# A change to a kernel

A Trainium2 kernel in raw Bass. Each change is traced through the code before it is run; then its result is given, and at the end why.

## The inputs

The reference program's inputs, by name, type and shape:

~~~text
L0_attn_x: float32 [8, 1024, 128]
L0_attn_w_wave: float32 [128, 24]
L0_attn_b_wave: float32 [24]
L0_attn_w_query: float32 [128, 128]
L0_attn_b_query: float32 [128]
L0_attn_key_weight: float32 [16]
L0_attn_w_se1: float32 [128, 32]
L0_attn_b_se1: float32 [32]
L0_attn_w_se2: float32 [32, 128]
L0_attn_b_se2: float32 [128]
L0_attn_w_out: float32 [128, 128]
L0_ffn_shared_w1: float32 [512, 128]
L0_ffn_shared_w2: float32 [128, 512]
L0_ffn_experts_w1: float32 [8, 512, 128]
L0_ffn_experts_w2: float32 [8, 128, 512]
L0_ffn_gate_w: float32 [8, 128]
~~~

## The kernel

This version passes the check below. Parts that the changes do not touch are left out, as marked.

~~~python
from contextlib import ExitStack
import concourse.bass as bass
from concourse import mybir
def build_program(nc, x, w_wave, b_wave, w_query, b_query, key_weight, w_se1, b_se1, w_se2, b_se2,
                  w_out, shared_w1, shared_w2, experts_w1, experts_w2, gate_w, out):
    F32, F32R, BF16 = mybir.dt.float32, mybir.dt.float32r, mybir.dt.bfloat16
    U32 = mybir.dt.uint32
    ALU = mybir.AluOpType
    ACT = mybir.ActivationFunctionType
    AX = mybir.AxisListType.X
    P = 128
    B, L, C = x.shape
    NT = L // P
    NH = w_wave.shape[1] // 3
    D = C // NH
    NW, NQ = w_wave.shape[1], w_query.shape[1]
    NP = NW + NQ
    MAXK = 16
    NK = MAXK + 1
    NE = experts_w1.shape[0]
    HID = experts_w1.shape[1]
    NHC = HID // P
    HALF = L // 2
    EPS = 1e-5
    LOW, HIGH = 264, 336
    MAGIC = float(3 * 2 ** 22)
    NU = 2 * (NE + 1)
    HB = P // 2
    NJ = L // HB
    def window(j):
        first, end = j * HB - LOW, j * HB + HIGH
        if first < 0:
            return 0, 0, 0, -(-end // P)
        if end > L:
            c = first // P
            return 0, c, c * P, NT - c
        copy = 1 if first % P == SHIFTS[1] else 2
        return copy, first // P, first, -(-(end - first) // P)
    SHIFTS = (0, (-LOW) % P, (HB - LOW) % P)
    SLOTS = [(j, i) for j in range(NJ) for i in range(window(j)[3])]
    SLOTS_BEFORE = [sum(window(k)[3] for k in range(j)) for j in range(NJ + 1)]
    NS = len(SLOTS)
    WMAX = P * max(window(j)[3] for j in range(NJ))
    MISS = -256.0
    UNITS_AFTER = (2, 2, 2, 2, 2, 2, 2, 1)
    NX, NWT = 2, 3
    ctx = ExitStack()
    with ctx:
        def sb(name, shape, dt=F32):
            return ctx.enter_context(nc.sbuf_tensor(name, shape, dt))
        def sem(name):
            return ctx.enter_context(nc.semaphore(name))
        ident = sb("ident", [P, P])
        ident_bf = sb("ident_bf", [P, P], BF16)
        rows = sb("rows", [P, L])
        half_ident = sb("half_ident", [P, HB])
# ... lines 57 to 65 left out
        se1_w = sb("se1_w", [P, C // 4])
# ... lines 67 to 70 left out
        gate_raw = sb("gate_raw", [NE, C])
        gate_wT = sb("gate_wT", [P, NE])
# ... lines 73 to 78 left out
        xnT = sb("xnT", [P, L])
# ... lines 80 to 95 left out
        slope_parts = sb("slope_parts", [P, 2, NT * NH], F32R)
# ... lines 97 to 115 left out
        slope_diag = sb("slope_diag", [P, 2, NH, HB], F32R)
# ... lines 117 to 135 left out
        se_tanh, se_lin = shared[0:C // 4, 0:L], shared[0:C // 4, L:2 * L]
        se_gate, out_tanh, attn = shared[:, 2 * L:3 * L], shared[:, 3 * L:4 * L], shared[:, 4 * L:5 * L]
        xn2 = shared[:, 5 * L:6 * L].rearrange("p (t c) -> p t c", t=NT)
        xn2T = shared[:, 6 * L:7 * L]
        next_xT = shared[:, 8 * L:9 * L]
        rdenom_wide = shared[:, 7 * L:8 * L].rearrange("p (n d) -> p n d", d=D)
        bank = [ctx.enter_context(nc.psum_tensor(f"bank{i}", [P, 512], F32)) for i in range(8)]
        turn = bank[0:NX]
        ahead_ps = bank[2]
        mixed = bank[3:5]
        misc = bank[4]
        up = bank[5:7]
        down = bank[7]
        NGW = 2 * (NE + 1)
        NG = 5 * NT
        NR = 2 * NT + NT * NH
        MAX_AT = 2 * NG + 2 * NR
        names = ("setup_consts setup_act setup_dve raw_loaded_even raw_loaded_odd small_loaded gate_turned "
                 "weights_turned weights_hi weights_free "
                 "x_loaded res_loaded var2_ready rstd2_ready var_ready rstd_ready xn_ready x_ready rows_moved xn_turned xnT_ready "
                 "proj_done proj_ready tanh_ready silu_ready wave_ready geometry geometry_twice "
                 "geometry_out params params_twice params_out max_ready max_rows_even max_rows_odd sums_ready "
                 "sums_exp sums_masked wide_ready candidates window_ready slopes_ready "
                 "first_candidates first_windows first_rows "
                 "exponents weights_ready mixed_slot gathered "
                 "rdenom_turned mix_ready se1_done se1_tanh se1_ready se2_done se2_tanh "
                 "gated out_done out_tanh_ready x1_ready xn2_ready xn2_turned xn2T_ready hi_ready lo_ready "
                 "logits_done logits_read gap_ready gap_tanh up_done silu_done down_done acc_done stored "
                 "dve_seq pool_seq").split()
        s = {n: sem(n) for n in names}
# ... lines 166 to 170 left out
            def __init__(self, eng, sem):
                self.eng, self.sem, self.n = eng, sem, 0
            def __call__(self, ins):
                self.n += 1
                ins.then_inc(self.sem, 1)
            def wait(self):
                self.eng.wait_ge(self.sem, self.n)
        def clear_semaphores():
            with nc.Block(no_gpsimd_drain=True) as block:
                @block.sync
                def _(sp):
                    for n in names[0::5]:
                        sp.sem_clear(s[n])
                @block.gpsimd
                def _(pool):
                    for n in names[1::5]:
                        pool.sem_clear(s[n])
                @block.scalar
                def _(act):
                    for n in names[2::5]:
                        act.sem_clear(s[n])
                @block.vector
                def _(dve):
                    for n in names[3::5]:
                        dve.sem_clear(s[n])
                @block.tensor
                def _(pe):
                    for n in names[4::5]:
                        pe.sem_clear(s[n])
        def setup():
            with nc.Block() as block:
                @block.sync
                def _(sp):
                    sp.dma_start(x_in[:], x_dram[:, 0:NT, :]).then_inc(s["x_loaded"], 16)
                    sp.wait_ge(s["x_loaded"], 16)
                @block.gpsimd
                def _(pool):
                    seq = Chain(pool, s["pool_seq"])
                    nc.gpsimd.memset(ident[:], 0.0)
                    seq(nc.gpsimd.memset(ident_bf[:], 0.0))
                    seq.wait()
                    for m in (ident, ident_bf):
                        nc.gpsimd.affine_select(out=m[:], in_=m[:], compare_op=ALU.not_equal, fill=1.0,
                                                base=0, pattern=[[-1, P]], channel_multiplier=1)
                    nc.gpsimd.memset(minus_half[:], -0.5)
                    iota = dict(allow_small_or_imprecise_dtypes=True)
                    nc.gpsimd.iota(rows[:], [[1, L]], base=0, channel_multiplier=0, **iota)
                    nc.gpsimd.iota(centers, [[P, NT]], base=0, channel_multiplier=1, **iota)
                    nc.gpsimd.iota(strides[:, 0:NK], [[1, NK]], base=0, channel_multiplier=0, **iota)
                    nc.gpsimd.iota(strides[:, NK:], [[-1, MAXK]], base=-1, channel_multiplier=0, **iota)
                    nc.gpsimd.iota(falling[:], [[-1, NK]], base=MAXK, channel_multiplier=0, **iota)
                    nc.gpsimd.iota(expert_ids[:], [[1, NE]], base=0, channel_multiplier=0,
                                   **iota).then_inc(s["setup_consts"], 1)
                @block.scalar
                def _(act):
                    small = [(w_proj[:, 0:NW], w_wave), (w_proj[:, NW:NP], w_query),
                             (bias_proj[:, 0:NW], b_wave.partition_broadcast(P)),
                             (bias_proj[:, NW:NP], b_query.partition_broadcast(P)),
                             (key_w[:, 0, :], key_weight.partition_broadcast(P)),
                             (se1_w[:], w_se1), (se2_w[:], w_se2),
                             (se1_b[:, 0:1], b_se1.rearrange("(p a) -> p a", a=1)),
                             (se2_b[:, 0:1], b_se2.rearrange("(p a) -> p a", a=1)),
                             (out_w[:], w_out), (gate_raw[:], gate_w)]
                    for dst, src in small:
                        act.dma_start(dst, src).then_inc(s["small_loaded"], 16)
                    act.wait_ge(s["gate_turned"], 1)
                    nc.scalar.activation(gate_wT[:], misc[:, 0:NE], ACT.Copy)
                @block.tensor
                def _(pe):
                    pe.wait_ge(s["setup_consts"], 1)
                    pe.wait_ge(s["small_loaded"], 16 * 11)
                    nc.tensor.transpose(misc[:, 0:NE], gate_raw[:], ident[0:NE, 0:NE]
                                        ).then_inc(s["gate_turned"], 1)
                @block.vector
                def _(dve):
                    dve.wait_ge(s["setup_consts"], 1)
                    for hf in range(2):
                        for i in range(2):
                            nc.vector.tensor_copy(pick[:, hf, i * HB:(i + 1) * HB], ident[:, hf * HB:(hf + 1) * HB])
                    nc.vector.tensor_tensor(half_ident[:], ident[:, 0:HB], ident[:, HB:P], ALU.add)
                    nc.vector.tensor_reduce(stats[:, 0, 0:2, 0:4], ident[:].rearrange(
                        "p (g q d) -> p q g d", q=2, d=D), AX, ALU.add).then_inc(s["dve_seq"], 1)
                    dve.wait_ge(s["dve_seq"], 1)
                    nc.vector.tensor_reduce(parity[:], stats[:, 0, 0:2, 0:4], AX, ALU.add)
                    for r in range(2):
                        for h in range(NH):
                            for i in range(2):
                                nc.vector.tensor_scalar(miss_diag[0:HB, r, h, i * HB:(i + 1) * HB],
                                                        ident[0:HB, 0:HB], MISS, None, ALU.mult)
                    for k in range(2):
                        nc.vector.tensor_scalar(miss[HB:HB + 2, k, :], rows[HB:HB + 2, 0:WMAX], 0.0, 1.0,
                                                ALU.mult, ALU.add)
                    dve.wait_ge(s["small_loaded"], 16 * 11)
                    for h in range(1, NH):
                        nc.vector.tensor_copy(key_w[:, h, :], key_w[:, 0, :])
                    nc.vector.tensor_scalar(se1_b[:, 1:2], se1_b[:, 0:1], 0.5, None, ALU.mult)
                    nc.vector.tensor_scalar(se2_b[:, 1:2], se2_b[:, 0:1], 0.5, None, ALU.mult)
                    nc.vector.tensor_scalar(out_w[:], out_w[:], 0.5, None, ALU.mult)
        def step(b, attention, ffn, ahead):
# ... lines 270 to 272 left out
            def ffn_units(n):
                for _ in range(n):
                    plan.extend(units.pop(0) if units else [])
            def begin(n):
                plan.extend([("exponent", n), ("exp", n)])
# ... lines 278 to 292 left out
            if attention:
                begun = 0
                for t in range(NT):
                    for n in range(SLOTS_BEFORE[2 * t], SLOTS_BEFORE[2 * t + 2]):
                        if n >= begun:
                            begin(n)
                            begun = n + 1
                        if n - NX >= SLOTS_BEFORE[2 * t]:
                            plan.append(("product", n - NX))
                        j, i = SLOTS[n]
                        if i == window(j)[3] - 1:
                            plan += behind[j]
                    last = SLOTS_BEFORE[2 * t + 2] - 1
                    count = UNITS_AFTER[t]
                    unit = units.pop(0) if units and count else []
                    plan += unit[0:1] + [("product", last - 1)] + unit[1:2] + [("product", last)]
                    if count > 1:
                        plan += unit[NHC:] + unit[2:NHC]
                        ffn_units(count - 2)
                        unit = units.pop(0) if units else []
                        plan += unit[0:NHC]
                    else:
                        plan += unit[2:NHC]
                    plan.append(("gather", t))
                    if t + 1 < NT:
                        for n in range(last + 1, last + 1 + NX):
                            begin(n)
                            begun = n + 1
                    plan += unit[NHC:]
                for k in range(5):
                    plan.append(("post", k))
                    if k < 4:
                        ffn_units(1)
# ... lines 326 to 337 left out
            def expert_of(m):
                return m // (NE + 1), (m - 1) % (NE + 1) if m % (NE + 1) else NE
            with nc.Block(no_gpsimd_drain=True) as block:
                @block.sync
                def _(sp):
                    def load_max_rows(t, done):
                        for part in range(2):
                            sp.dma_start(miss_diag[HB + part:HB + part + 1, t % 2].bitcast(F32),
                                         max_parts[t * NH:(t + 1) * NH, part, :].bitcast(F32)).then_inc(done, 16)
                    def store(hf):
                        sp.dma_start(out_dram[:, bass.ds((b - 1) * NT + hf * NT // 2, NT // 2), :],
                                     acc[:, hf * NT // 2:(hf + 1) * NT // 2]).then_inc(s["stored"], 16)
                    if attention:
                        sp.dma_start(x_res[:], x_dram[:, bass.ds(b * NT, NT), :]).then_inc(s["res_loaded"], 16)
                        for a in range(2):
                            r = SHIFTS[a + 1]
                            sp.dma_start(moved[0:P - r, a], xn[r:P, 0:NT - 1]).then_inc(s["rows_moved"], 16)
                            sp.dma_start(moved[P - r:P, a], xn[0:r, 1:NT]).then_inc(s["rows_moved"], 16)
                        if ahead:
                            sp.dma_start(x_in[:], x_dram[:, bass.ds((b + 1) % B * NT, NT), :]
                                         ).then_inc(s["x_loaded"], 16)
                        for t in range(2, NT):
                            sp.wait_ge(s["exponents"], SLOTS_BEFORE[2 * t - 2])
                            load_max_rows(t, max_rows[t % 2])
                    if ffn:
                        sp.wait_ge(s["acc_done"], NE + 1)
                        store(0)
                    if ahead:
                        sp.wait_ge(s["max_ready"], 1)
                        for t in range(2):
                            load_max_rows(t, s["first_rows"])
                    if ffn:
                        sp.wait_ge(s["acc_done"], 2 * (NE + 1))
                        store(1)
                        sp.wait_ge(s["stored"], 32)
                    if attention:
                        sp.wait_ge(max_rows[0], 16 * (NT - 2))
                        sp.wait_ge(max_rows[1], 16 * (NT - 2))
                        sp.wait_ge(s["rows_moved"], 64)
                        sp.wait_ge(s["res_loaded"], 16)
                    if ahead:
                        sp.wait_ge(s["first_rows"], 64)
                        if attention:
                            sp.wait_ge(s["x_loaded"], 16)
                @block.gpsimd
                def _(pool):
                    seq = Chain(pool, s["pool_seq"])
                    def reciprocal_root(a):
                        pool.wait_ge(s[("var_ready", "var2_ready")[a]], 1)
                        nc.gpsimd.tensor_tensor(rstd[:, a], var_eps[:, a], minus_half[:, a], ALU.pow
                                                ).then_inc(s[("rstd_ready", "rstd2_ready")[a]], 1)
                    def base(j, first=False):
                        _, _, lo, chunks = window(j)
                        w = chunks * P
                        k = j % 2
                        of = twice[:, k].rearrange("p (i t) -> p i t", t=NT)[:, :, j // 2:j // 2 + 1]
                        if first:
                            pool.wait_ge(s["geometry_out"], 1)
                            if attention:
                                pool.wait_ge(s["window_ready"], NJ - 2)
                        elif j >= 4:
                            pool.wait_ge(s["window_ready"], j - 3)
                        r = samp[:, k, 0:w]
                        seq(nc.gpsimd.tensor_scalar(r, rows[:, lo:lo + w], of[:, 3], of[:, 4], ALU.mult, ALU.add))
                        seq.wait()
                        nc.gpsimd.tensor_scalar(r, r, MAGIC, MAGIC - MAXK, ALU.add, ALU.max
                                                ).then_inc(s["first_candidates" if first else "candidates"], 1)
                    def terms(part):
                        a = part % 2
                        v = sums[:, a].rearrange("p (t h) k -> p t h k", t=NT)
                        if part < 2:
                            seq(nc.gpsimd.tensor_tensor(
                                v, (slope_s[:], slope_e)[a].unsqueeze(3).broadcast_to([P, NT, NH, NK]),
                                kept[:].unsqueeze(2).broadcast_to([P, NT, NH, NK]), ALU.mult))
                        elif part < 4:
                            seq.wait()
                            nc.gpsimd.tensor_tensor(
                                v, v, neg_max[:].unsqueeze(3).broadcast_to([P, NT, NH, NK]), ALU.add
                                ).then_inc(s["sums_ready"], 1)
                        else:
                            pool.wait_ge(s["sums_exp"], 1)
                            nc.gpsimd.tensor_tensor(
                                v, v, some[:].unsqueeze(2).broadcast_to([P, NT, NH, NK]), ALU.mult
                                ).then_inc(s["sums_masked"], 1)
                    for what, n in plan:
                        if what == "ffn norm" and n == 0:
                            reciprocal_root(1)
                        elif what == "ahead root":
                            reciprocal_root(0)
                        elif what == "ahead" and n == 11:
                            base(0, first=True)
                            base(1, first=True)
                        elif what == "base":
                            base(n)
                        elif what == "sums" and n != 4 and n != 7:
                            terms(n if n < 4 else n - 1)
                @block.scalar
                def _(act):
                    def copy(dst, src):
                        return nc.scalar.activation(dst, src, ACT.Copy)
                    def load_weights(batch):
                        for g in range(4 * batch, min(4 * batch + 4, NGW)):
                            e = g % (NE + 1)
                            w1, w2 = (experts_w1[e], experts_w2[e]) if e < NE else (shared_w1, shared_w2)
                            src = w1.rearrange("(k p) d -> p k d", p=P) if g <= NE else w2
                            dst = raw[:, g % 8, :]
                            if g <= NE:
                                dst = dst.rearrange("p (k d) -> p k d", d=C)
                            act.dma_start(dst, src).then_inc(raw_loaded[batch % 2], 16)
                    def keep_weights(g):
                        act.wait_ge(s["weights_turned"], g + 1)
                        e = g % (NE + 1)
                        dst = w1_hi[:, e, :] if g <= NE else w2T[:, e].rearrange("p k d -> p (k d)")
                        copy(dst, up[g % 2][:]).then_inc(s["weights_hi"], 1)
                        if g % 4 == 3:
                            load_weights(g // 4 + 2)
                    def ffn_head():
                        for i in range(2):
                            act.wait_ge(s["xn2_turned"], i + 1)
                            copy(xT_hi[:, i * HALF:(i + 1) * HALF], up[i][:]).then_inc(s["hi_ready"], 1)
                            copy(xn2T[:, i * HALF:(i + 1) * HALF], up[i][:]).then_inc(s["xn2T_ready"], 1)
                    def gap_tanh():
                        act.wait_ge(s["gap_ready"], 1)
                        nc.scalar.activation(gap[:], gap[:], ACT.Tanh, scale=0.5).then_inc(s["gap_tanh"], 1)
                    def prepare(part):
                        if part in (2, 3):
                            i = part - 2
                            act.wait_ge(s["xn_turned"], i + 1)
                            copy(next_xT[:, i * HALF:(i + 1) * HALF], ahead_ps[:]).then_inc(s["xnT_ready"], 1)
                        elif part == 7:
                            act.wait_ge(s["proj_ready"], 3)
# ... lines 469 to 483 left out
                    def exps(n):
                        act.wait_ge(s["exponents"], n + 1)
                        if n >= NWT:
                            act.wait_ge(s["mixed_slot"], n - NWT + 1)
                        nc.scalar.activation(weightT[:, n % NWT], turn[n % NX][:], ACT.Exp
                                             ).then_inc(s["weights_ready"], 1)
                    def sums_exp():
                        act.wait_ge(s["sums_ready"], 2)
                        flat = sums[:].rearrange("p a n k -> p (a n k)")
                        nc.scalar.activation(flat, flat, ACT.Exp).then_inc(s["sums_exp"], 1)
                    def unit(n):
                        m, k = n // NHC, n % NHC
                        if m >= 2 and k == 0:
                            act.wait_ge(s["down_done"], m - 1)
                        act.wait_ge(s["up_done"], n + 1)
                        nc.scalar.activation(hidden[:, m % 2, k, :], up[n % 2][:], ACT.Silu
                                             ).then_inc(s["silu_done"], 1)
                    def post(part):
                        for i in range(2):
                            half = slice(i * HALF, (i + 1) * HALF)
                            if part == 1:
                                act.wait_ge(s["se1_done"], i + 1)
                                nc.scalar.activation(se_tanh[:, half], mixed[i][0:C // 4, :], ACT.Tanh,
                                                     scale=0.5, bias=se1_b[:, 1:2]).then_inc(s["se1_tanh"], 1)
                            elif part == 2:
                                act.wait_ge(s["se2_done"], i + 1)
                                nc.scalar.activation(se_gate[:, half], turn[i][:], ACT.Tanh,
                                                     scale=0.5, bias=se2_b[:, 1:2]).then_inc(s["se2_tanh"], 1)
                            elif part == 3 + i:
# ... lines 513 to 536 left out
                def _(pe):
                    def turn_all(src, banks, signal):
                        for i, ps in enumerate(banks):
                            turn_four(lambda t: src(4 * i + t), ps, signal)
                    def turn_four(src, ps, signal):
                        for t in range(4):
                            ins = nc.tensor.transpose(ps[:, t * P:(t + 1) * P], src(t), ident[:])
                        ins.then_inc(s[signal], 1)
                    def turn_weights(g):
                        if g % 4 == 0:
                            pe.wait_ge(raw_loaded[g // 4 % 2], 16 * (4 * (g // 8) + min(4, NGW - g)))
                        if g >= 2:
                            pe.wait_ge(s["weights_hi"], g - 1)
                            pe.wait_ge(s["weights_free"], min(g - 1, NE + 1))
                        for k in range(NHC):
                            ins = nc.tensor.transpose(up[g % 2][:, k * P:(k + 1) * P],
                                                      raw[:, g % 8, k * P:(k + 1) * P], ident[:])
                        ins.then_inc(s["weights_turned"], 1)
                    def ffn_turn():
                        pe.wait_ge(s["xn2_ready"], 1)
                        turn_all(lambda t: xn2[:, t, :], up, "xn2_turned")
                    def ffn_logits():
                        pe.wait_ge(s["xn2T_ready"], 2)
                        for t in range(NT):
                            ins = nc.tensor.matmul(down[:, t * NE:(t + 1) * NE], xn2T[:, t * P:(t + 1) * P],
                                                   gate_wT[:], start=True, stop=True)
                        ins.then_inc(s["logits_done"], 1)
# ... lines 564 to 584 left out
                    def geometry_twice():
                        pe.wait_ge(s["geometry"], 1)
                        pe.wait_ge(s["proj_ready"], 3)
                        for hf in range(2):
                            ins = nc.tensor.matmul(ahead_ps[:, hf * NG:(hf + 1) * NG], pick[:, hf, :], token[:, 0:NG],
                                                   start=True, stop=True)
                        ins.then_inc(s["geometry_twice"], 1)
                    def params_twice():
                        pe.wait_ge(s["params"], 1)
                        pe.wait_ge(s["geometry_out"], 1)
                        for hf in range(2):
                            nc.tensor.matmul(ahead_ps[:, 2 * NG + hf * NR:2 * NG + (hf + 1) * NR], pick[:, hf, :],
                                             token[:, NG:NG + NR], start=True, stop=True)
                        nc.tensor.transpose(ahead_ps[0:NT * NH, MAX_AT:MAX_AT + P],
                                            neg_max[:].rearrange("p t h -> p (t h)"), ident[:]
                                            ).then_inc(s["params_twice"], 1)
                    def exponent(n):
                        j, i = SLOTS[n]
                        k = j % 2
                        if i == 0 and j >= 2:
                            pe.wait_ge(s["window_ready"], j - 1)
                            pe.wait_ge(s["slopes_ready"], j - 1)
                        if i == 0 and j >= 4:
                            pe.wait_ge(max_rows[j // 2 % 2], 32 * (j // 4))
                        if n >= NX:
                            pe.wait_ge(s["weights_ready"], n - NX + 1)
                        cols = slice(i * P, (i + 1) * P)
                        nc.tensor.matmul(turn[n % NX][:], dist[:, k, cols],
                                         slope_diag[:, k].rearrange("p h l -> p (h l)"), start=True, stop=False)
                        nc.tensor.matmul(turn[n % NX][:], miss[:, k, cols],
                                         miss_diag[:, j // 2 % 2, :, k * HB:(k + 1) * HB], start=False, stop=True
                                         ).then_inc(s["exponents"], 1)
                    def product(n):
                        j, i = SLOTS[n]
                        copy, c0, _, chunks = window(j)
                        pe.wait_ge(s["weights_ready"], n + 1)
                        if copy and i == 0:
                            pe.wait_ge(s["rows_moved"], 64)
                        if i == 0 and j >= 4:
                            pe.wait_ge(s["gathered"], j // 2 - 1)
                        rows_of = xn[:, c0 + i, :] if copy == 0 else moved[:, copy - 1, c0 + i, :]
                        for g in range(4):
                            ins = nc.tensor.matmul(mixed[j // 2 % 2][32 * g:32 * g + 32, j % 2 * P:(j % 2 + 1) * P],
                                                   rows_of[:, 32 * g:32 * g + 32], weightT[:, n % NWT, g * P:(g + 1) * P],
                                                   start=i == 0, stop=i == chunks - 1)
                        ins.then_inc(s["mixed_slot"], 1)
                    def unit_up(n):
                        m, k = n // NHC, n % NHC
                        hf, e = expert_of(m)
# ... lines 634 to 656 left out
                        ins.then_inc(s["down_done"], 1)
                    def post(part):
                        if part == 0:
                            pe.wait_ge(s["wide_ready"], 1)
                            pe.wait_ge(s["weights_ready"], NS)
                            turn_all(lambda t: rdenom_wide[:, t * NH:(t + 1) * NH, :].rearrange("p h d -> p (h d)"),
                                     turn, "rdenom_turned")
                            return
                        for i in range(2):
                            half = slice(i * HALF, (i + 1) * HALF)
                            if part == 1:
                                pe.wait_ge(s["mix_ready"], i + 1)
                                nc.tensor.matmul(mixed[i][0:C // 4, :], se1_w[:], xnT[:, half],
                                                 start=True, stop=True).then_inc(s["se1_done"], 1)
                            elif part == 2:
                                pe.wait_ge(s["se1_ready"], i + 1)
                                nc.tensor.matmul(turn[i][:], se2_w[:], se_lin[:, half],
                                                 start=True, stop=True).then_inc(s["se2_done"], 1)
                            elif part == 3 + i:
                                pe.wait_ge(s["gated"], i + 1)
# ... lines 677 to 701 left out
                def _(dve):
                    seq = Chain(dve, s["dve_seq"])
                    V = nc.vector
                    def step_of(ins):
                        seq(ins)
                        seq.wait()
                    def over(a, n):
                        return a.unsqueeze(2).broadcast_to([P, a.shape[1], n])
                    def norm(a, src, var_done):
                        for t in range(NT):
                            ins = V.bn_stats(stats[:, a, t, :], src[:, t, :])
                        step_of(ins)
                        for t in range(NT):
                            ins = V.bn_aggr(mean_var[:, a, t, :], stats[:, a, t, :])
                        step_of(ins)
                        V.tensor_scalar(var_eps[:, a], mean_var[:, a, :, 1], EPS, None, ALU.add
                                        ).then_inc(s[var_done], 1)
                    def normalize(a, src, dst, rstd_done, done):
                        dve.wait_ge(s[rstd_done], 1)
                        for t in range(NT):
                            ins = V.tensor_scalar(dst[:, t, :], src[:, t, :], mean_var[:, a, t, 0:1],
                                                  rstd[:, a, t:t + 1], ALU.subtract, ALU.mult)
                        ins.then_inc(s[done], 1)
# ... lines 725 to 738 left out
                    def gate_table():
                        dve.wait_ge(s["gap_tanh"], 1)
                        V.tensor_scalar(gate12[:, 0], gap[:], -0.5, 0.5, ALU.mult, ALU.add)
                        step_of(V.tensor_scalar(gate12[:, 1], gap[:], 0.5, 0.5, ALU.mult, ALU.add))
                        for i, dst in enumerate((gates, picked)):
                            step_of(V.tensor_tensor(dst[:], expert_ids[:].unsqueeze(1).broadcast_to([P, NT, NE]),
                                                    over(top_idf[:, :, i], NE), ALU.is_equal))
                            step_of(V.tensor_tensor(dst[:], dst[:], over(gate12[:, i], NE), ALU.mult))
                        seq(V.tensor_tensor(gates[:], gates[:], picked[:], ALU.add))
                    def ffn_low():
                        for i in range(2):
                            half = slice(i * HALF, (i + 1) * HALF)
                            dve.wait_ge(s["hi_ready"], i + 1)
                            dve.wait_ge(s["xn2T_ready"], i + 1)
                            V.tensor_tensor(xT_lo[:, half], xn2T[:, half], xT_hi[:, half].bitcast(F32),
                                            ALU.subtract).then_inc(s["lo_ready"], 1)
                    def prepare(part):
                        if part == 0:
# ... lines 757 to 777 left out
                            parameters()
                        elif part == 10:
                            parameters_twice()
                        elif part == 11:
                            for j in range(2):
                                base(j, first=True)
                                slopes(j, first=True)
                    def silus():
                        dve.wait_ge(s["tanh_ready"], 1)
                        step_of(V.tensor_scalar(half_tanh, half_tanh, 0.5, 0.5, ALU.mult, ALU.add))
                        V.tensor_tensor(proj, proj, half_tanh, ALU.mult).then_inc(s["silu_ready"], 1)
                        dve.wait_ge(s["silu_ready"], 1)
                        qw = half_tanh[:, :, 0:NQ]
                        step_of(V.tensor_tensor(qw, proj[:, :, NW:NP],
                                                key_w[:].rearrange("p h d -> p (h d)").unsqueeze(1).broadcast_to([P, NT, NQ]),
                                                ALU.mult))
                        seq(V.tensor_reduce(qk[:], qw.rearrange("p t (h d) -> p t h d", d=D), AX, ALU.add))
# ... lines 795 to 841 left out
                    def parameters_twice():
# ... lines 843 to 848 left out
                        seq(V.tensor_copy(slope_parts[:], late[:, :, 2 * NT:]))
                        step_of(V.tensor_copy(max_parts[:, 0, :], ahead_ps[0:NT * NH, MAX_AT:MAX_AT + P]))
                        V.tensor_tensor(max_parts[:, 1, :], ahead_ps[0:NT * NH, MAX_AT:MAX_AT + P],
                                        max_parts[:, 0, :].bitcast(F32), ALU.subtract).then_inc(s["max_ready"], 1)
                        seq.wait()
                        low = slope_parts[HB:P]
                        step_of(V.tensor_tensor(low, late[HB:P, :, 2 * NT:], low.bitcast(F32), ALU.subtract))
                    def base(j, first=False):
                        _, _, lo, chunks = window(j)
                        w = chunks * P
                        k = j % 2
                        of = twice[:, k].rearrange("p (i t) -> p i t", t=NT)[:, :, j // 2:j // 2 + 1]
                        if first:
                            dve.wait_ge(s["first_candidates"], j + 1)
                            seq.wait()
                        else:
                            dve.wait_ge(s["candidates"], j - 1)
                        wait_exponents(j, first)
                        p, d = place[:, k, 0:w], dist[:, k, 0:w]
                        r = samp[:, k, 0:w]
                        step_of(V.tensor_scalar(r, r, MAGIC + MAXK, MAGIC, ALU.min, ALU.subtract))
                        step_of(V.tensor_scalar(p, r[0:HB], of[0:HB, 0], of[0:HB, 2], ALU.mult, ALU.add))
                        bits = r.bitcast(U32)
                        seq(V.tensor_scalar(bits, bits, 0x7FFFFFFF, None, ALU.bitwise_and))
                        step_of(V.scalar_tensor_tensor(p, p, of[0:HB, 1], rows[0:HB, lo:lo + w],
                                                       ALU.add, ALU.subtract))
                        V.tensor_scalar(d, r, of[:, 5], of[:, 6], ALU.min, ALU.max)
                        step_of(V.tensor_scalar(above[:, 0:w], p, 1.0, None, ALU.is_ge))
                        V.scalar_tensor_tensor(miss[0:HB, k, 0:w], p, 0.0, above[:, 0:w], ALU.is_lt, ALU.add
                                               ).then_inc(s["first_windows" if first else "window_ready"], 1)
                    def wait_exponents(j, first):
                        if not first:
                            dve.wait_ge(s["exponents"], SLOTS_BEFORE[j - 1])
                        elif attention:
                            dve.wait_ge(s["exponents"], SLOTS_BEFORE[NJ - 1 + j])
                    def slopes(j, first=False):
                        wait_exponents(j, first)
                        part = slope_parts[:, j % 2, j // 2 * NH:(j // 2 + 1) * NH].bitcast(F32)
                        V.tensor_tensor(slope_diag[:, j % 2], half_ident[:].unsqueeze(1).broadcast_to([P, NH, HB]),
                                        over(part, HB), ALU.mult
                                        ).then_inc(s["first_windows" if first else "slopes_ready"], 1)
                    def denominators():
                        dve.wait_ge(s["sums_masked"], 2)
                        step_of(V.tensor_reduce(sum_zu[:], sums[:], AX, ALU.add))
                        step_of(V.scalar_tensor_tensor(denom[:], sum_zu[:, 0], 1e-8, sum_zu[:, 1], ALU.mult, ALU.add))
                        step_of(V.reciprocal(rdenom[:], denom[:]))
                        V.tensor_copy(rdenom_wide, over(rdenom[:], D)).then_inc(s["wide_ready"], 1)
                    def gather(t):
                        dve.wait_ge(s["mixed_slot"], SLOTS_BEFORE[2 * t + 2])
                        part = mixed[t % 2][:, 0:2 * P].rearrange("p (j q l) -> p q j l", j=2, q=2)
                        dst = xnT[:, t * P:(t + 1) * P].rearrange("p (j l) -> p j l", j=2)
                        step_of(V.tensor_scalar(dst, part[:, 0], parity[:, 0:1], None, ALU.mult))
                        V.scalar_tensor_tensor(dst, part[:, 1], parity[:, 1:2], dst, ALU.mult, ALU.add
                                               ).then_inc(s["gathered"], 1)
                    def unit(m):
                        hf, e = expert_of(m)
# ... lines 905 to 920 left out
                    def post(part):
                        if part == 0:
                            dve.wait_ge(s["gathered"], NT)
                            for i in range(2):
                                half = slice(i * HALF, (i + 1) * HALF)
                                dve.wait_ge(s["rdenom_turned"], i + 1)
                                V.tensor_tensor(xnT[:, half], xnT[:, half], turn[i][:], ALU.mult
                                                ).then_inc(s["mix_ready"], 1)
                            return
                        for i in range(2):
                            half = slice(i * HALF, (i + 1) * HALF)
                            if part == 1:
                                dve.wait_ge(s["se1_tanh"], i + 1)
                                step_of(V.tensor_scalar(se_lin[:, half], mixed[i][0:C // 4, :],
                                                        se1_b[:, 0:1], 0.5, ALU.add, ALU.mult))
                                V.scalar_tensor_tensor(se_lin[:, half], se_tanh[:, half], 1.0, se_lin[:, half],
                                                       ALU.add, ALU.mult).then_inc(s["se1_ready"], 1)
                            elif part == 2:
                                dve.wait_ge(s["se2_tanh"], i + 1)
                                V.scalar_tensor_tensor(xnT[:, half], se_gate[:, half], 1.0, xnT[:, half],
# ... lines 941 to 951 left out
                    for what, n in plan:
                        if what == "weights" and n <= NE:
                            dve.wait_ge(s["weights_hi"], n + 1)
                            V.tensor_tensor(w1_lo[:, n, :], up[n % 2][:], w1_hi[:, n, :].bitcast(F32),
                                            ALU.subtract).then_inc(s["weights_free"], 1)
                        elif what == "ffn norm" and n == 0:
                            norm(1, x1, "var2_ready")
# ... lines 959 to 966 left out
                        elif what == "ahead":
                            prepare(n)
                        elif what == "base":
                            base(n)
                        elif what == "sums" and n == 7:
                            denominators()
                        elif what == "slopes":
                            slopes(n)
                        elif what == "gather":
                            gather(n)
                        elif what == "down":
                            unit(n)
                        elif what == "post":
                            post(n)
# ... lines 981 to 988 left out
_INS = ['L0_attn_x', 'L0_attn_w_wave', 'L0_attn_b_wave', 'L0_attn_w_query', 'L0_attn_b_query',
# ... lines 990 to 992 left out
def kernel(**inputs):
# ... lines 994 to 998 left out
    for name in _INS:
        a = np.ascontiguousarray(inputs[name])
        arrays[f"in_{name}"] = a
        args.append(nc.dram_tensor(f"in_{name}", a.shape, mybir.dt.from_np(a.dtype), kind="ExternalInput").ap())
    shape = inputs['L0_attn_x'].shape
    result = nc.dram_tensor("out_x", shape, mybir.dt.float32, kind="ExternalOutput").ap()
# ... lines 1005 to 1008 left out
~~~

## The check

Each version is built for the chip and then run in the instruction-level simulator with its race detector on. The run must end, and the outputs must be finite and agree with the reference within bounds. A version can fail by a data race, a semaphore race, a deadlock, NaN or inf, wrong values, a read of memory that it has not written, or a refusal by the build. The simulator fills memory that was never written with NaN and refuses most reads of bytes that still belong to an earlier tile.

## Change 1, to the kernel above

~~~diff
--- before.py
+++ after.py
@@ -43,7 +43,8 @@
     WMAX = P * max(window(j)[3] for j in range(NJ))
     MISS = -256.0
     UNITS_AFTER = (2, 2, 2, 2, 2, 2, 2, 1)
-    NX, NWT = 2, 3
+    NX, NWT = 3, 3
+    LAG = 2
     ctx = ExitStack()
     with ctx:
         def sb(name, shape, dt=F32):
@@ -141,9 +142,9 @@
         rdenom_wide = shared[:, 7 * L:8 * L].rearrange("p (n d) -> p n d", d=D)
         bank = [ctx.enter_context(nc.psum_tensor(f"bank{i}", [P, 512], F32)) for i in range(8)]
         turn = bank[0:NX]
-        ahead_ps = bank[2]
-        mixed = bank[3:5]
-        misc = bank[4]
+        ahead_ps = bank[3]
+        mixed = bank[4]
+        gate_ps = (mixed, turn[2])
         up = bank[5:7]
         down = bank[7]
         NGW = 2 * (NE + 1)
@@ -156,7 +157,7 @@
                  "proj_done proj_ready tanh_ready silu_ready wave_ready geometry geometry_twice "
                  "geometry_out params params_twice params_out max_ready max_rows_even max_rows_odd sums_ready "
                  "sums_exp sums_masked wide_ready candidates window_ready slopes_ready "
-                 "first_candidates first_windows first_rows "
+                 "parts_ready first_slopes first_candidates first_windows first_rows "
                  "exponents weights_ready mixed_slot gathered "
                  "rdenom_turned mix_ready se1_done se1_tanh se1_ready se2_done se2_tanh "
                  "gated out_done out_tanh_ready x1_ready xn2_ready xn2_turned xn2T_ready hi_ready lo_ready "
@@ -234,12 +235,12 @@
                     for dst, src in small:
                         act.dma_start(dst, src).then_inc(s["small_loaded"], 16)
                     act.wait_ge(s["gate_turned"], 1)
-                    nc.scalar.activation(gate_wT[:], misc[:, 0:NE], ACT.Copy)
+                    nc.scalar.activation(gate_wT[:], mixed[:, 0:NE], ACT.Copy)
                 @block.tensor
                 def _(pe):
                     pe.wait_ge(s["setup_consts"], 1)
                     pe.wait_ge(s["small_loaded"], 16 * 11)
-                    nc.tensor.transpose(misc[:, 0:NE], gate_raw[:], ident[0:NE, 0:NE]
+                    nc.tensor.transpose(mixed[:, 0:NE], gate_raw[:], ident[0:NE, 0:NE]
                                         ).then_inc(s["gate_turned"], 1)
                 @block.vector
                 def _(dve):
@@ -297,8 +298,8 @@
                         if n >= begun:
                             begin(n)
                             begun = n + 1
-                        if n - NX >= SLOTS_BEFORE[2 * t]:
-                            plan.append(("product", n - NX))
+                        if n - LAG >= SLOTS_BEFORE[2 * t]:
+                            plan.append(("product", n - LAG))
                         j, i = SLOTS[n]
                         if i == window(j)[3] - 1:
                             plan += behind[j]
@@ -315,7 +316,7 @@
                         plan += unit[2:NHC]
                     plan.append(("gather", t))
                     if t + 1 < NT:
-                        for n in range(last + 1, last + 1 + NX):
+                        for n in range(last + 1, last + 1 + LAG):
                             begin(n)
                             begun = n + 1
                     plan += unit[NHC:]
@@ -402,6 +403,17 @@
                         seq.wait()
                         nc.gpsimd.tensor_scalar(r, r, MAGIC, MAGIC - MAXK, ALU.add, ALU.max
                                                 ).then_inc(s["first_candidates" if first else "candidates"], 1)
+                    def slopes(j, first=False):
+                        if first:
+                            pool.wait_ge(s["parts_ready"], 1)
+                        if not first:
+                            pool.wait_ge(s["exponents"], SLOTS_BEFORE[j - 1])
+                        elif attention:
+                            pool.wait_ge(s["exponents"], SLOTS_BEFORE[NJ - 1 + j])
+                        part = slope_parts[:, j % 2, j // 2 * NH:(j // 2 + 1) * NH].bitcast(F32)
+                        nc.gpsimd.tensor_tensor(slope_diag[:, j % 2], half_ident[:].unsqueeze(1).broadcast_to([P, NH, HB]),
+                                        part.unsqueeze(2).broadcast_to([P, NH, HB]), ALU.mult
+                                        ).then_inc(s["first_slopes" if first else "slopes_ready"], 1)
                     def terms(part):
                         a = part % 2
                         v = sums[:, a].rearrange("p (t h) k -> p t h k", t=NT)
@@ -427,8 +439,13 @@
                         elif what == "ahead" and n == 11:
                             base(0, first=True)
                             base(1, first=True)
+                            slopes(0, first=True)
+                            slopes(1, first=True)
+                            pool.wait_ge(s["first_slopes"], 2)
                         elif what == "base":
                             base(n)
+                        elif what == "slopes":
+                            slopes(n)
                         elif what == "sums" and n != 4 and n != 7:
                             terms(n if n < 4 else n - 1)
                 @block.scalar
@@ -503,7 +520,7 @@
                             half = slice(i * HALF, (i + 1) * HALF)
                             if part == 1:
                                 act.wait_ge(s["se1_done"], i + 1)
-                                nc.scalar.activation(se_tanh[:, half], mixed[i][0:C // 4, :], ACT.Tanh,
+                                nc.scalar.activation(se_tanh[:, half], gate_ps[i][0:C // 4, :], ACT.Tanh,
                                                      scale=0.5, bias=se1_b[:, 1:2]).then_inc(s["se1_tanh"], 1)
                             elif part == 2:
                                 act.wait_ge(s["se2_done"], i + 1)
@@ -620,11 +637,11 @@
                         pe.wait_ge(s["weights_ready"], n + 1)
                         if copy and i == 0:
                             pe.wait_ge(s["rows_moved"], 64)
-                        if i == 0 and j >= 4:
-                            pe.wait_ge(s["gathered"], j // 2 - 1)
+                        if i == 0 and j % 2 == 0 and j:
+                            pe.wait_ge(s["gathered"], j // 2)
                         rows_of = xn[:, c0 + i, :] if copy == 0 else moved[:, copy - 1, c0 + i, :]
                         for g in range(4):
-                            ins = nc.tensor.matmul(mixed[j // 2 % 2][32 * g:32 * g + 32, j % 2 * P:(j % 2 + 1) * P],
+                            ins = nc.tensor.matmul(mixed[32 * g:32 * g + 32, j % 2 * P:(j % 2 + 1) * P],
                                                    rows_of[:, 32 * g:32 * g + 32], weightT[:, n % NWT, g * P:(g + 1) * P],
                                                    start=i == 0, stop=i == chunks - 1)
                         ins.then_inc(s["mixed_slot"], 1)
@@ -660,13 +677,13 @@
                             pe.wait_ge(s["wide_ready"], 1)
                             pe.wait_ge(s["weights_ready"], NS)
                             turn_all(lambda t: rdenom_wide[:, t * NH:(t + 1) * NH, :].rearrange("p h d -> p (h d)"),
-                                     turn, "rdenom_turned")
+                                     turn[0:2], "rdenom_turned")
                             return
                         for i in range(2):
                             half = slice(i * HALF, (i + 1) * HALF)
                             if part == 1:
                                 pe.wait_ge(s["mix_ready"], i + 1)
-                                nc.tensor.matmul(mixed[i][0:C // 4, :], se1_w[:], xnT[:, half],
+                                nc.tensor.matmul(gate_ps[i][0:C // 4, :], se1_w[:], xnT[:, half],
                                                  start=True, stop=True).then_inc(s["se1_done"], 1)
                             elif part == 2:
                                 pe.wait_ge(s["se1_ready"], i + 1)
@@ -781,7 +798,6 @@
                         elif part == 11:
                             for j in range(2):
                                 base(j, first=True)
-                                slopes(j, first=True)
                     def silus():
                         dve.wait_ge(s["tanh_ready"], 1)
                         step_of(V.tensor_scalar(half_tanh, half_tanh, 0.5, 0.5, ALU.mult, ALU.add))
@@ -852,7 +868,8 @@
                                         max_parts[:, 0, :].bitcast(F32), ALU.subtract).then_inc(s["max_ready"], 1)
                         seq.wait()
                         low = slope_parts[HB:P]
-                        step_of(V.tensor_tensor(low, late[HB:P, :, 2 * NT:], low.bitcast(F32), ALU.subtract))
+                        V.tensor_tensor(low, late[HB:P, :, 2 * NT:], low.bitcast(F32), ALU.subtract
+                                        ).then_inc(s["parts_ready"], 1)
                     def base(j, first=False):
                         _, _, lo, chunks = window(j)
                         w = chunks * P
@@ -881,12 +898,6 @@
                             dve.wait_ge(s["exponents"], SLOTS_BEFORE[j - 1])
                         elif attention:
                             dve.wait_ge(s["exponents"], SLOTS_BEFORE[NJ - 1 + j])
-                    def slopes(j, first=False):
-                        wait_exponents(j, first)
-                        part = slope_parts[:, j % 2, j // 2 * NH:(j // 2 + 1) * NH].bitcast(F32)
-                        V.tensor_tensor(slope_diag[:, j % 2], half_ident[:].unsqueeze(1).broadcast_to([P, NH, HB]),
-                                        over(part, HB), ALU.mult
-                                        ).then_inc(s["first_windows" if first else "slopes_ready"], 1)
                     def denominators():
                         dve.wait_ge(s["sums_masked"], 2)
                         step_of(V.tensor_reduce(sum_zu[:], sums[:], AX, ALU.add))
@@ -895,7 +906,7 @@
                         V.tensor_copy(rdenom_wide, over(rdenom[:], D)).then_inc(s["wide_ready"], 1)
                     def gather(t):
                         dve.wait_ge(s["mixed_slot"], SLOTS_BEFORE[2 * t + 2])
-                        part = mixed[t % 2][:, 0:2 * P].rearrange("p (j q l) -> p q j l", j=2, q=2)
+                        part = mixed[:, 0:2 * P].rearrange("p (j q l) -> p q j l", j=2, q=2)
                         dst = xnT[:, t * P:(t + 1) * P].rearrange("p (j l) -> p j l", j=2)
                         step_of(V.tensor_scalar(dst, part[:, 0], parity[:, 0:1], None, ALU.mult))
                         V.scalar_tensor_tensor(dst, part[:, 1], parity[:, 1:2], dst, ALU.mult, ALU.add
@@ -931,7 +942,7 @@
                             half = slice(i * HALF, (i + 1) * HALF)
                             if part == 1:
                                 dve.wait_ge(s["se1_tanh"], i + 1)
-                                step_of(V.tensor_scalar(se_lin[:, half], mixed[i][0:C // 4, :],
+                                step_of(V.tensor_scalar(se_lin[:, half], gate_ps[i][0:C // 4, :],
                                                         se1_b[:, 0:1], 0.5, ALU.add, ALU.mult))
                                 V.scalar_tensor_tensor(se_lin[:, half], se_tanh[:, half], 1.0, se_lin[:, half],
                                                        ALU.add, ALU.mult).then_inc(s["se1_ready"], 1)
@@ -970,8 +981,6 @@
                             base(n)
                         elif what == "sums" and n == 7:
                             denominators()
-                        elif what == "slopes":
-                            slopes(n)
                         elif what == "gather":
                             gather(n)
                         elif what == "down":
~~~

### Trace

**Step 1. The hunks in order.**
- `NX, NWT = 3, 3` and `LAG = 2`: the exponent ring goes from two PSUM banks to three; the plan's distance becomes its own constant.
- Banks: `turn` = 0, 1, 2; `ahead_ps` = 3; `mixed` = 4 alone; `gate_ps` = banks 4 and 2; the name `misc` goes.
- Names: `parts_ready` and `first_slopes` are added.
- Setup: the gate transpose and its copy use `mixed`, still bank 4.
- Plan: products and early begins use `LAG`.
- Pool: gains `slopes`, called at "ahead" 11 and at "slopes".
- Post part 1 on ACT, PE and DVE: `gate_ps[i]`. Post part 0 on PE: `turn[0:2]`.
- Product and gather: one `mixed` bank, with a new `gathered` wait.
- DVE: `slopes` and its calls go; the low-part write signals `parts_ready` in place of `step_of`.

**Step 2. Constants.** `UNITS_AFTER` has eight entries and a half fills a 512-column bank, so NT = 8, L = 1024, NJ = 16. Chunks per window are 3, 4, 4, 5, then 5 for windows 4 to 12, then 4, 4, 3. So NS = 72, with `SLOTS_BEFORE` at 0, 3, 7, 11, 16 to start and 61, 65, 69, 72 to end.

**Step 3. Can exponent n overwrite a turn bank still being read?** `if n >= NX: pe.wait_ge(s["weights_ready"], n - NX + 1)`. For n = 3 the wait is 1, so exp 0 has finished with bank 0. For n = 36 it is 34, so exp 33 is done, also bank 0. For n = 71 it is 69, so exp 68 is done, and 68 % 3 = 71 % 3 = 2. ACT reads `turn[n % NX]` after `exponents` reaches n + 1. The ring of three closes.

**Step 4. Does the weightT ring still move?** exp n waits `mixed_slot >= n - 2`, hence product n - 3. The plan emits begin(n), then product(n - 2), so product n - 3 precedes begin(n). At the first boundary last = 6: products 5 and 6, gather 0, then begin 7 and 8. exp 7 needs product 4 and exp 8 needs product 5, both earlier. At the last pair, windows 14 and 15 run slots 65 to 71; exp 71 needs product 68, emitted after begin 70. No cycle.

**Step 5. Does one `mixed` bank lose data?** Product for even j > 0 with i = 0 waits `gathered >= j // 2`: j = 2 waits for 1, j = 8 for 4, j = 14 for 7. Gather t raises the count to t + 1 on its second instruction; the first read of the bank was completed through `step_of`. Thus gather(0) is done with bank 4 before window 2 writes. The plan has "gather" t ahead of the first product of t + 1, so the wait is met. Odd windows follow in PE order, and the Trainium skill's TensorE page states that matmuls complete in program order.

Accumulation bits: window 1 starts at columns 128:256 with `start=i == 0`, clearing bits in the bank by quadrant. Per the Trainium skill's PSUM page only bits are cleared, not data, and window 0's group has already ended. DVE reads only after `mixed_slot` reaches 7, 16 and so on to 72, so no bank conflict exists.

**Step 6. The post banks.** Part 0 on PE waits `weights_ready >= NS`, so ACT has left banks 0 to 2. `turn[0:2]` keeps the signal at two increments. Part 1 writes bank 4 after `mix_ready >= 1`, which DVE raises after `gathered >= NT`. Bank 2 is then free because every exp is done. ACT reads `gate_ps[i]` after `se1_done`, and DVE after `se1_tanh`, so the two do not overlap on a bank. Part 2 writes banks 0 and 1 after both `mix_ready` waits. Later parts of post are left out.

**Step 7. Who writes what Pool's `slopes` reads?** The high part is `seq(V.tensor_copy(slope_parts[:], ...))`, and the next `step_of` waits past it before the low write. The low write now raises `parts_ready`, and Pool waits for 1. Both halves are complete. `half_ident` comes from setup, a block earlier. The removed `step_of` wait protected only DVE's own slopes among the printed readers. Operands are SBUF float data, so the GpSimd ban on PSUM is kept. Shapes are [P, NH, HB] throughout, and each core stays on its own partitions.

**Step 8. Can Pool overwrite `slope_diag` under PE?** slopes(2) waits `exponents >= SLOTS_BEFORE[1]` = 3, so window 0 is done; slopes(15) waits for 65, so window 13 is done. First slopes wait for 69 and 72. These are the waits DVE had. PE window j waits `slopes_ready >= j - 1`: 1 for j = 2, 14 for j = 15, and Pool supplies 14.

**Step 9. Can DVE rewrite `slope_parts` while Pool still reads it?** DVE order used to cover this. Now slopes(15) must finish before exponent 69 or later, hence before `mixed_slot` 72, which gather(7) awaits on DVE. That the rewrite of `slope_parts` comes after that gather is likely; the exact plan lines are left out.

**Step 10. Could Pool block the plan?** Pool takes slopes at the plan position where DVE took it, with the same exponent waits, already earlier in the plan. `parts_ready` comes from "ahead" 10, before 11. Waits point backwards in the plan as far as printed.

**Step 11. Semaphore counts.** `first_windows` falls from four increments to two. No printed line waits on it; a wait in left-out text cannot be assumed. Pool's `first_slopes >= 2` settles its last writes before the block ends, which matters with `no_gpsimd_drain=True`. Both new names fall into the stride-five clears. The remaining uses of `misc`, `mixed[i]` or `turn` in left-out lines are not visible.

**Step 12. Forecast.** No printed access is left unordered and no printed count unmet. The riskiest new access is Pool's read of `slope_parts`, closed by `pool.wait_ge(s["parts_ready"], 1)`; next is the single `mixed` bank, closed by `pe.wait_ge(s["gathered"], j // 2)`. The residue is the unseen waiter of `first_windows`. The version is expected to pass.

Verdict before the run: it passes the check (chance of passing: 74 in 100).

### Result

The version passed the check.

## Why change 1 passed

A near version failed with a semaphore race:

~~~text
SemaphoreRace: PE (I-574) clears semaphore 144:first_windows from 4 to 0 but is not ordered after these increments of it, which may then land after it:
  Pool (I-293) (incremented it to 1)
  Pool (I-295) (incremented it to 2)
~~~

From that version to this one:

~~~diff
--- before.py
+++ after.py
@@ -158,5 +158,5 @@
                  "geometry_out params params_twice params_out max_ready max_rows_even max_rows_odd sums_ready "
                  "sums_exp sums_masked wide_ready candidates window_ready slopes_ready "
-                 "parts_ready first_candidates first_windows first_rows "
+                 "parts_ready first_slopes first_candidates first_windows first_rows "
                  "exponents weights_ready mixed_slot gathered "
                  "rdenom_turned mix_ready se1_done se1_tanh se1_ready se2_done se2_tanh "
@@ -414,5 +414,5 @@
                         nc.gpsimd.tensor_tensor(slope_diag[:, j % 2], half_ident[:].unsqueeze(1).broadcast_to([P, NH, HB]),
                                         part.unsqueeze(2).broadcast_to([P, NH, HB]), ALU.mult
-                                        ).then_inc(s["first_windows" if first else "slopes_ready"], 1)
+                                        ).then_inc(s["first_slopes" if first else "slopes_ready"], 1)
                     def terms(part):
                         a = part % 2
@@ -442,4 +442,5 @@
                             slopes(0, first=True)
                             slopes(1, first=True)
+                            pool.wait_ge(s["first_slopes"], 2)
                         elif what == "base":
                             base(n)
~~~

The place that the near version broke is the end of Pool's work for "ahead" 11. The two first `slopes` calls raise a semaphore as the last Pool work of "ahead" 11, and `clear_semaphores` later clears it from another engine, with blocks opened under `no_gpsimd_drain=True`. An increment that no engine has waited for may then land after the clear.

The near version shows this: Pool's two increments went to `first_windows`, the name DVE's `base` also raises when `first`. The message has PE clearing `first_windows` from 4 to 0, unordered after Pool I-293 and I-295, which made it 1 and 2. The message blames only the Pool pair.

The passing version gives Pool its own `first_slopes` and adds `pool.wait_ge(s["first_slopes"], 2)`. Pool therefore waits for its own two completions before it goes on, and `first_windows` keeps DVE's two increments. The deciding rule, that a clear must be ordered after every increment, comes from the message. The Trainium skill's GPSIMD page says completion gates what waits on the semaphore and does not hold back the next Pool instruction. Which printed or unseen line orders DVE's two increments is not shown.

On a chip. No chip run of this version is shown, and a pass in the simulator leaves that open.

The trace in hindsight. Step 11 decided it: "`first_slopes >= 2` settles its last writes before the block ends, which matters with `no_gpsimd_drain=True`". It named the line but spoke of writes, where the near run concerns increments against a clear. Step 12 then ranked `parts_ready` and the `mixed` bank as riskiest and left this line out.

Step 2 recounts to 72 slots.

The pass settles, for the simulator, the doubt over an unseen waiter of `first_windows`: the count of two suffices. Step 9 rested on plan lines left out, and steps 6, 10 and 11 stopped at left-out text; the run reported no fault there.

To carry over. When work that signals a semaphore moves to another engine, check that the clear of the semaphore is ordered after each of its increments, above all Pool's last ones in a block without a Pool drain.
